# A change to a kernel

A Trainium2 kernel in Tile for eight cores. Each change is traced through the code before it is run; then its result is given, and at the end why.

## The inputs

From the reference program:

~~~python
kernel_name = 'mk_adaln_d1_jaxref_r8_2581e8'
~~~

The reference program's inputs, by name, type and shape, before any split over the cores:

~~~text
L0_attn_x: bfloat16 [16, 512, 128]
L0_attn_Wq: bfloat16 [128, 128]
L0_attn_bq: bfloat16 [128]
L0_attn_Wk: bfloat16 [128, 128]
L0_attn_bk: bfloat16 [128]
L0_attn_Wv: bfloat16 [128, 128]
L0_attn_bv: bfloat16 [128]
L0_attn_Wo: bfloat16 [128, 128]
L0_attn_bo: bfloat16 [128]
L0_attn_ln_g: bfloat16 [128]
L0_attn_ln_b: bfloat16 [128]
L0_ffn_router_w: bfloat16 [128, 8]
L0_ffn_w_in: bfloat16 [8, 128, 128]
L0_ffn_b_in: bfloat16 [8, 128]
L0_ffn_w_out: bfloat16 [8, 128, 128]
L0_ffn_b_out: bfloat16 [8, 128]
L0_c: bfloat16 [16, 128]
L0_wmod: bfloat16 [128, 768]
~~~

## The kernel

This version passes the check below. Lines that stand in the diff are not repeated here, as marked.

~~~python
# ... lines 1 to 5 stand in the diff
    get_dma_mask_from_physical,
    logical_to_physical_core_id,
)
F32 = mybir.dt.float32
BF16 = mybir.dt.bfloat16
ACT = mybir.ActivationFunctionType
ALU = mybir.AluOpType
AX = mybir.AxisListType
ENG = mybir.EngineType
N_CORES = 8
S = 2
P = 128
J = 4
JH = 2
C = 128
H = 16
D = 8
E = 8
T = J * P
EPS = 1e-5
def input_shard_spec():
    mesh = ("core_a", "core_b", "hbm")
    return {"L0_attn_x": (mesh, None, None), "L0_c": (mesh, None)}
def kernel(tc, ins, outs):
    nc = tc.nc
    out = outs[0]
    pe, act, dve, pool_e, sp = nc.tensor, nc.scalar, nc.vector, nc.gpsimd, nc.sync
# ... lines 33 to 44 stand in the diff
        cT = sb.tile([P, S], BF16, name="cT")
        wmod = sb.tile([P, 6 * C], BF16, name="wmod")
        rw = sb.tile([P, E], BF16, name="rw")
        w_in = sb.tile([P, E, C], BF16, name="w_in")
# ... lines 49 to 114 stand in the diff
            rstd = wk.tile([P, J], F32, name="rstd")
            for j in range(J):
                dve.bn_stats(out=st[:, j, :], in_=x_sb[:, s, j, :])
            for j in range(J):
                dve.bn_aggr(out=mv[:, j, :], in_=st[:, j, :])
            act.activation(out=rstd[:], in_=mv[:, :, 1], func=ACT.Ln, bias=eps[:])
            act.activation(out=rstd[:], in_=rstd[:], func=ACT.Exp, scale=-0.5)
            ln1[s] = (mv, rstd)
        def norm1(s, j, eng):
# ... lines 124 to 311 stand in the diff
            dve.reciprocal(out=rk[:], in_=st_ps[:, C : C + 1])
            stt = wk.tile([P, C], F32, name="stt")
# ... lines 314 to 375 stand in the diff
            rs = wk.tile([P, J], F32, name="rs")
# ... lines 377 to 444 stand in the diff
                me = arm.logical % N_CORES
                if me == 0:
                    cc.wait_entry_barrier(synchronizes=[])
                    for i, (s, h) in enumerate(pieces):
                        total = 0
# ... lines 450 to 456 stand in the diff
                else:
                    root = PhysicalAddress.from_phys(logical_to_physical_core_id(arm.logical - me))
                    mask_e = get_dma_mask_from_physical(arm.pa.phys, root.phys)
                    for i, (s, h) in enumerate(pieces):
                        cc.remote_dma(land[:, me, s, h * JH : (h + 1) * JH, :], y_sb[s][h][:],
                                      remote_sem=cc.sems[i], pid=root.pnc, routing_id=root.rid,
                                      dma_engine_mask=mask_e)
~~~

## The check

Each version is built for the chip and then run in the instruction-level simulator with its race detector on. The run must end, and the outputs must be finite and agree with the reference within bounds. A version can fail by a data race, a semaphore race, a deadlock, NaN or inf, wrong values, a read of memory that it has not written, or a refusal by the build. The simulator fills memory that was never written with NaN and refuses most reads of bytes that still belong to an earlier tile. Tile gives a tile its slot at its first write; tiles of one tag take their slots in the order in which the code first writes them, while other ready work may be reordered; a deadlock over slots is found when the kernel is built.

## Change 1, to the kernel above

~~~diff
--- before.py
+++ after.py
@@ -1,5 +1,4 @@
-import concourse.bass as bass
-import concourse.tile as tile
+import heapq
 from concourse import mybir
 from concourse.libnrt import (
     PhysicalAddress,
@@ -33,12 +32,15 @@
     with (
         tc.tile_pool(name="sb", bufs=1) as sb,
         tc.tile_pool(name="work", bufs=2) as wk,
-        tc.tile_pool(name="hbuf", bufs=4) as hb,
+        tc.tile_pool(name="hbuf", bufs=6) as hb,
         tc.psum_pool(name="ps", bufs=1) as ps,
     ):
-        def bank(s, i, name, shape=(P, 512), dt=F32):
-            return ps.tile(list(shape), dt, name=name, tag=f"bank{s}{i}")
-        act.preload_act_table_set("natural_log_exp_and_others")
+        def bank(at, name, shape=(P, 512), dt=F32):
+            return ps.tile(list(shape), dt, name=name, tag=f"bank{at[0]}{at[1]}")
+        def flat(ap):
+            return ap.rearrange("p j t -> p (j t)")
+        def col(n):
+            return ins[n].rearrange("(c o) -> c o", o=1)
         x_sb = sb.tile([P, S, J, C], BF16, name="x_sb")
         wnat = sb.tile([P, 4, C], BF16, name="wnat")
         colb = sb.tile([P, 16], BF16, name="colb")
@@ -49,66 +51,105 @@
         w_out = sb.tile([P, E, C], BF16, name="w_out")
         b_out = sb.tile([E, C], BF16, name="b_out")
         land = sb.tile([P, N_CORES, S, J, C], BF16, name="land")
-        x_in = ins["L0_attn_x"]
-        def col(n):
-            return ins[n].rearrange("(c o) -> c o", o=1)
-        act.dma_start(out=cT[:], in_=ins["L0_c"].rearrange("s c -> c s"))
-        sp.dma_start(out=x_sb[:, 0], in_=x_in[0].rearrange("(p j) c -> p j c", j=J))
-        act.dma_start(out=wmod[:], in_=ins["L0_wmod"][:, :])
-        sp.dma_start(out=wnat[:, 0, :], in_=ins["L0_attn_Wk"][:, :])
-        sp.dma_start(out=wnat[:, 1, :], in_=ins["L0_attn_Wq"][:, :])
-        sp.dma_start(out=x_sb[:, 1], in_=x_in[1].rearrange("(p j) c -> p j c", j=J))
-        sp.dma_start(out=wnat[:, 2, :], in_=ins["L0_attn_Wv"][:, :])
-        sp.dma_start(out=colb[:, 12:13], in_=col("L0_attn_bq"))
-        sp.dma_start(out=colb[:, 13:14], in_=col("L0_attn_bv"))
-        sp.dma_start(out=wnat[:, 3, :], in_=ins["L0_attn_Wo"][:, :])
-        sp.dma_start(out=colb[:, 10:11], in_=col("L0_attn_ln_g"))
-        sp.dma_start(out=colb[:, 11:12], in_=col("L0_attn_ln_b"))
-        sp.dma_start(out=colb[:, 14:15], in_=col("L0_attn_bo"))
-        sp.dma_start(out=w_out[:], in_=ins["L0_ffn_w_out"].rearrange("e h d -> h e d"))
-        sp.dma_start(out=w_in[:], in_=ins["L0_ffn_w_in"].rearrange("e d h -> d e h"))
-        sp.dma_start(out=rw[:], in_=ins["L0_ffn_router_w"][:, :])
-        sp.dma_start(out=colb[:, 0:8], in_=ins["L0_ffn_b_in"].rearrange("e h -> h e"))
-        sp.dma_start(out=b_out[:], in_=ins["L0_ffn_b_out"][:, :])
         ci = sb.tile([P, 2, P], BF16, name="ci")
         cmat, ident = ci[:, 0, :], ci[:, 1, :]
         eps = sb.tile([P, 1], F32, name="eps")
+        ones = sb.tile([P, S], BF16, name="ones")
         inv_c = sb.tile([P, P], BF16, name="inv_c")
         headones = sb.tile([P, H], BF16, name="headones")
+        mask = sb.tile([P, H, D], BF16, name="mask")
+        maskf = mask[:].rearrange("p h d -> p (h d)")
         spread = sb.tile([P, J, H, D], BF16, name="spread")
-        dve.memset(ident, 1.0)
-        dve.memset(eps[:], EPS)
-        dve.memset(headones[:], 1.0)
-        dve.memset(spread[:], 1.0)
-        dve.memset(inv_c[:], 1.0 / C)
-        nqm, gates, vs = [], [], []
-        for s in range(S):
-            nqm.append(sb.tile([P, P], BF16, name=f"nqm{s}"))
-            dve.memset(nqm[s][:, J * H :], 0.0)
-            vs.append(sb.tile([P, J, C + 1], BF16, name=f"v{s}"))
-            dve.memset(vs[s][:, :, C : C + 1], 1.0)
-        inv_blk = sb.tile([P, J, P], BF16, name="inv_blk")
-        dve.memset(inv_blk[:], 0.0)
-        for j in range(J):
-            dve.memset(inv_blk[:, j, 32 * j : 32 * j + 32], 1.0 / C)
         hsel = sb.tile([P, J, 2, J, H], BF16, name="hsel")
-        dve.memset(hsel[:], 0.0)
         zeros = sb.tile([P, P], BF16, name="zeros")
-        dve.memset(zeros[:], 0.0)
-        for s in range(S):
-            gates.append(sb.tile([P, J, P], BF16, name=f"gates{s}"))
-            dve.memset(gates[s][:], 0.0)
+        ident4 = ident.unsqueeze(1).to_broadcast([P, J, P])
+        zeros4 = zeros[:].unsqueeze(1).to_broadcast([P, J, P])
+        nqm = [sb.tile([P, P], BF16, name=f"nqm{s}") for s in range(S)]
+        vs = [sb.tile([P, J, C + 1], BF16, name=f"v{s}") for s in range(S)]
+        gates = [sb.tile([P, J, P], BF16, name=f"gates{s}") for s in range(S)]
         bo_s = sb.tile([P, S, C], BF16, name="bo_s")
-        dve.memset(bo_s[:], 0.0)
-        pool_e.affine_select(out=ident, in_=ident, pattern=[[-1, P]], compare_op=ALU.is_equal,
-                             fill=0.0, base=0, channel_multiplier=1)
-        pool_e.affine_select(out=headones[:], in_=headones[:], pattern=[[-D, H]], compare_op=ALU.is_ge,
-                             fill=0.0, base=0, channel_multiplier=1)
-        pool_e.affine_select(out=headones[:], in_=headones[:], pattern=[[D, H]], compare_op=ALU.is_ge,
-                             fill=0.0, base=D - 1, channel_multiplier=-1)
-        ident4 = ident.unsqueeze(1).to_broadcast([P, J, P])
         xn = [sb.tile([P, J, C], BF16, name=f"xn{s}") for s in range(S)]
+        cm = sb.tile([P, S], F32, name="cm")
+        sil = sb.tile([P, S], F32, name="sil")
+        sc = sb.tile([P, 2, S], BF16, name="sc")
+        modc = sb.tile([P, 5, S], F32, name="modc")
+        sa_c, ca_c, ga_c, sb_c, cb_c = (modc[:, i, :] for i in range(5))
+        cols = sb.tile([P, 16], F32, name="cols")
+        g_c, bq_c = cols[:, 10:11], cols[:, 12:13]
+        wT = sb.tile([P, 4, C], BF16, name="wT")
+        WK, WQ, WV, WO = (wT[:, i, :] for i in range(4))
+        bvm = sb.tile([P, C], F32, name="bvm")
+        gac = sb.tile([P, S], F32, name="gac")
+        gt = sb.tile([P, S], F32, name="gt")
+        gs = sb.tile([P, S], F32, name="gs")
+        wog = sb.tile([P, S, C], BF16, name="wog")
+        wo2 = sb.tile([P, S, 2, C], BF16, name="wo2")
+        rhsM = sb.tile([P, S, 3, C], BF16, name="rhsM")
+        bp = sb.tile([P, S], F32, name="bp")
+        xbT = sb.tile([P, S, J, P], BF16, name="xbT")
+        sgn = sb.tile([P, S, C], F32, name="sgn")
+        grow = sb.tile([P, S, C], F32, name="grow")
+        wo_s = sb.tile([P, S, E, C], BF16, name="wo_s")
+        sbb = sb.tile([P, S], BF16, name="sbb")
+        b_in_s = sb.tile([P, E, S], F32, name="b_in_s")
+        eqr = [sb.tile([P, J, P], BF16, name=f"eqr{s}") for s in range(S)]
+        mst = [sb.tile([P, 3, C], BF16, name=f"mst{s}") for s in range(S)]
+        h2T = [sb.tile([P, J, P], BF16, name=f"h2T{s}") for s in range(S)]
+        gT = [sb.tile([P, J, P], BF16, name=f"gT{s}") for s in range(S)]
+        g_sb = [sb.tile([P, E, T], BF16, name=f"g_sb{s}") for s in range(S)]
+        y_sb = [[sb.tile([P, JH, C], BF16, name=f"y{s}_{h}") for h in range(2)] for s in range(S)]
+        dst = out.rearrange("(r s) (p h j) c -> s h p r j c", s=S, h=2, j=JH)
         ln1 = [None] * S
+        def loads():
+            x_in = ins["L0_attn_x"]
+            sp.dma_start(out=x_sb[:, 0], in_=x_in[0].rearrange("(p j) c -> p j c", j=J))
+            act.dma_start(out=cT[:], in_=ins["L0_c"].rearrange("s c -> c s"))
+            act.dma_start(out=wmod[:], in_=ins["L0_wmod"][:, :])
+            sp.dma_start(out=wnat[:, 0, :], in_=ins["L0_attn_Wk"][:, :])
+            sp.dma_start(out=wnat[:, 1, :], in_=ins["L0_attn_Wq"][:, :])
+            sp.dma_start(out=x_sb[:, 1], in_=x_in[1].rearrange("(p j) c -> p j c", j=J))
+            sp.dma_start(out=colb[:, 12:13], in_=col("L0_attn_bq"))
+            sp.dma_start(out=wnat[:, 2, :], in_=ins["L0_attn_Wv"][:, :])
+            sp.dma_start(out=wnat[:, 3, :], in_=ins["L0_attn_Wo"][:, :])
+            sp.dma_start(out=colb[:, 13:14], in_=col("L0_attn_bv"))
+            sp.dma_start(out=colb[:, 10:11], in_=col("L0_attn_ln_g"))
+            sp.dma_start(out=colb[:, 11:12], in_=col("L0_attn_ln_b"))
+            sp.dma_start(out=colb[:, 14:15], in_=col("L0_attn_bo"))
+            sp.dma_start(out=w_out[:], in_=ins["L0_ffn_w_out"].rearrange("e h d -> h e d"))
+            sp.dma_start(out=b_out[:], in_=ins["L0_ffn_b_out"][:, :])
+            sp.dma_start(out=w_in[:], in_=ins["L0_ffn_w_in"].rearrange("e d h -> d e h"))
+            sp.dma_start(out=rw[:], in_=ins["L0_ffn_router_w"][:, :])
+            sp.dma_start(out=colb[:, 0:8], in_=ins["L0_ffn_b_in"].rearrange("e h -> h e"))
+        def constants():
+            dve.memset(zeros[:], 0.0)
+            dve.memset(ident, 1.0)
+            dve.memset(headones[:], 1.0)
+            dve.memset(eps[:], EPS)
+            dve.memset(ones[:], 1.0)
+            dve.memset(inv_c[:], 1.0 / C)
+            for s in range(S):
+                dve.memset(nqm[s][:, J * H :], 0.0)
+                dve.memset(vs[s][:, :, C : C + 1], 1.0)
+                dve.memset(gates[s][:], 0.0)
+            dve.memset(hsel[:], 0.0)
+            dve.memset(bo_s[:], 0.0)
+            pool_e.affine_select(out=ident, in_=ident, pattern=[[-1, P]], compare_op=ALU.is_equal,
+                                 fill=0.0, base=0, channel_multiplier=1)
+            pool_e.affine_select(out=headones[:], in_=headones[:], pattern=[[-D, H]], compare_op=ALU.is_ge,
+                                 fill=0.0, base=0, channel_multiplier=1)
+            pool_e.affine_select(out=headones[:], in_=headones[:], pattern=[[D, H]], compare_op=ALU.is_ge,
+                                 fill=0.0, base=D - 1, channel_multiplier=-1)
+            pool_e.memset(spread[:], 1.0)
+            pool_e.affine_select(out=spread[:], in_=spread[:], pattern=[[-H, J], [-1, H], [0, D]],
+                                 compare_op=ALU.is_equal, fill=0.0, base=0, channel_multiplier=1)
+            pool_e.tensor_copy(out=mask[:], in_=headones[:].unsqueeze(2).to_broadcast([P, H, D]))
+            warm_ps = bank((0, 3), "warm_ps")
+            for _ in range(10):
+                pe.matmul(warm_ps[:], lhsT=zeros[:], rhs=zeros4, start=True, stop=True)
+        def more_constants():
+            for j in range(J):
+                pool_e.tensor_copy(out=hsel[:, j, :, j, :], in_=headones[:].unsqueeze(1).to_broadcast([P, 2, H]))
+            pool_e.tensor_tensor(out=cmat, in0=ident, in1=inv_c[:], op=ALU.subtract)
         def stats1(s):
             st = wk.tile([P, J, 6], F32, name="st")
             mv = wk.tile([P, J, 2], F32, name="mv")
@@ -124,188 +165,169 @@
             mv, rstd = ln1[s]
             eng.tensor_scalar(out=xn[s][:, j, :], in0=x_sb[:, s, j, :], scalar1=mv[:, j, 0:1],
                               scalar2=rstd[:, j : j + 1], op0=ALU.subtract, op1=ALU.mult)
-        stats1(0)
-        cm = sb.tile([P, S], F32, name="cm")
-        dve.tensor_scalar(out=cm[:], in0=cT[:], scalar1=-80.0, scalar2=None, op0=ALU.max)
-        act.activation(out=cm[:], in_=cm[:], func=ACT.Exp, scale=-1.0)
-        dve.tensor_scalar(out=cm[:], in0=cm[:], scalar1=1.0, scalar2=None, op0=ALU.add)
-        dve.reciprocal(out=cm[:], in_=cm[:])
-        sil = sb.tile([P, S], F32, name="sil")
-        dve.tensor_tensor(out=sil[:], in0=cm[:], in1=cT[:], op=ALU.mult)
-        sc = sb.tile([P, 2, S], BF16, name="sc")
-        dve.tensor_copy(out=sc[:, 0, :], in_=sil[:])
-        dve.tensor_tensor(out=sc[:, 1, :], in0=sil[:], in1=sc[:, 0, :], op=ALU.subtract)
-        mod_ps = bank(1, 3, "mod_ps", (P, 5, S))
-        for blk in range(5):
-            for part in range(2):
-                pe.matmul(mod_ps[:, blk, :], lhsT=wmod[:, blk * C : (blk + 1) * C], rhs=sc[:, part, :],
-                          start=part == 0, stop=part == 1)
-        modc = sb.tile([P, 5, S], F32, name="modc")
-        dve.tensor_copy(out=modc[:], in_=mod_ps[:])
-        dve.tensor_scalar(out=modc[:, 1::3, :], in0=modc[:, 1::3, :], scalar1=1.0, scalar2=None, op0=ALU.add)
-        sa_c, ca_c, ga_c, sb_c, cb_c = (modc[:, i, :] for i in range(5))
-        for j in range(J):
-            norm1(0, j, pool_e if j == 3 else dve)
-        wT_ps = bank(1, 2, "wT_ps", (P, 4, C), BF16)
-        for i in range(3):
-            pe.transpose(wT_ps[:, i, :], wnat[:, i, :], ident)
-        wT = sb.tile([P, 4, C], BF16, name="wT")
-        act.copy(out=wT[:, 0:3, :], in_=wT_ps[:, 0:3, :])
-        WK, WQ, WV, WO = (wT[:, i, :] for i in range(4))
-        cols = sb.tile([P, 16], F32, name="cols")
-        dve.tensor_copy(out=cols[:, 10:15], in_=colb[:, 10:15])
-        g_c, lb_c, bq_c = cols[:, 10:11], cols[:, 11:12], cols[:, 12:13]
-        stats1(1)
-        for j in range(J):
-            norm1(1, j, pool_e if j >= 2 else dve)
-        pool_e.affine_select(out=spread[:], in_=spread[:], pattern=[[-H, J], [-1, H], [0, D]],
-                             compare_op=ALU.is_equal, fill=0.0, base=0, channel_multiplier=1)
-        mask = sb.tile([P, H, D], BF16, name="mask")
-        pool_e.tensor_copy(out=mask[:], in_=headones[:].unsqueeze(2).to_broadcast([P, H, D]))
-        maskf = mask[:].rearrange("p h d -> p (h d)")
-        for j in range(J):
-            pool_e.tensor_copy(out=hsel[:, j, :, j, :], in_=headones[:].unsqueeze(1).to_broadcast([P, 2, H]))
-        pool_e.tensor_tensor(out=cmat, in0=ident, in1=inv_c[:], op=ALU.subtract)
-        bv_ps = bank(1, 1, "bv_ps", (P, C))
-        pe.matmul(bv_ps[:], lhsT=colb[:, 13:14].to_broadcast([P, P]), rhs=ident, start=True, stop=True)
-        bvm = sb.tile([P, C], F32, name="bvm")
-        dve.tensor_tensor(out=bvm[:], in0=maskf, in1=bv_ps[:], op=ALU.mult)
-        prep = {}
-        def prep_wo():
-            gt = sb.tile([P, S], F32, name="gt")
+        def first_norm():
+            stats1(0)
+            dve.tensor_scalar(out=cm[:], in0=cT[:], scalar1=-80.0, scalar2=None, op0=ALU.max)
+            act.activation(out=cm[:], in_=cm[:], func=ACT.Exp, scale=-1.0)
+            act.activation(out=cm[:], in_=cm[:], func=ACT.Ln, bias=1.0)
+            act.activation(out=cm[:], in_=cm[:], func=ACT.Exp, scale=-1.0)
+            norm1(0, 3, pool_e)
+            norm1(0, 0, dve)
+            dve.tensor_tensor(out=sc[:, 0, :], in0=cm[:], in1=cT[:], op=ALU.mult)
+            dve.tensor_tensor(out=sil[:], in0=cm[:], in1=cT[:], op=ALU.mult)
+            norm1(0, 1, dve)
+            dve.tensor_tensor(out=sc[:, 1, :], in0=sil[:], in1=sc[:, 0, :], op=ALU.subtract)
+            norm1(0, 2, dve)
+        wT_ps = {}
+        def turn_weights(i0, i1, at):
+            wT_ps[i0] = bank(at, "wT_ps", (P, i1 - i0, C), BF16)
+            for i in range(i0, i1):
+                pe.transpose(wT_ps[i0][:, i - i0, :], wnat[:, i, :], ident)
+        def keep_weights(i0, i1):
+            act.copy(out=wT[:, i0:i1, :], in_=wT_ps[i0][:])
+        def modulation():
+            mod_ps = bank((1, 3), "mod_ps", (P, 5, S))
+            for blk in range(5):
+                for part in range(2):
+                    pe.matmul(mod_ps[:, blk, :], lhsT=wmod[:, blk * C : (blk + 1) * C], rhs=sc[:, part, :],
+                              start=part == 0, stop=part == 1 and blk % 3 != 1)
+                if blk % 3 == 1:
+                    pe.matmul(mod_ps[:, blk, :], lhsT=ident, rhs=ones[:], start=False, stop=True)
+            dve.tensor_copy(out=modc[:], in_=mod_ps[:])
+        def second_norm():
+            stats1(1)
+            norm1(1, 3, pool_e)
+            for j in range(3):
+                norm1(1, j, dve)
+        def masked_bv():
+            bv_ps = bank((1, 1), "bv_ps", (P, C))
+            pe.matmul(bv_ps[:], lhsT=colb[:, 13:14].to_broadcast([P, P]), rhs=ident, start=True, stop=True)
+            dve.tensor_tensor(out=bvm[:], in0=maskf, in1=bv_ps[:], op=ALU.mult)
+        def guarded_ga():
             dve.scalar_tensor_tensor(out=gt[:], in0=ga_c, scalar=-1.0, in1=ga_c, op0=ALU.mult, op1=ALU.max)
-            gs = sb.tile([P, S], F32, name="gs")
             dve.tensor_scalar(out=gs[:], in0=ga_c, scalar1=0.0, scalar2=2.0, op0=ALU.is_ge, op1=ALU.mult)
+            dve.tensor_copy(out=sbb[:], in_=sb_c)
             dve.tensor_scalar(out=gt[:], in0=gt[:], scalar1=0.25, scalar2=None, op0=ALU.max)
-            gac = sb.tile([P, S], F32, name="gac")
             dve.scalar_tensor_tensor(out=gac[:], in0=gs[:], scalar=-1.0, in1=gt[:], op0=ALU.add, op1=ALU.mult)
-            prep["gac"] = gac
-            wog = sb.tile([P, S, C], BF16, name="wog")
-            wo2 = sb.tile([P, S, 2, C], BF16, name="wo2")
-            rhsM = sb.tile([P, S, 3, C], BF16, name="rhsM")
-            wo2_ps = bank(1, 0, "wo2_ps", (P, S, 2, C))
             for s in range(S):
                 pool_e.tensor_scalar(out=wog[:, s, :], in0=wnat[:, 3, :], scalar1=gac[:, s : s + 1], scalar2=None,
                                      op0=ALU.mult)
+            for s in range(S):
                 pool_e.tensor_copy(out=rhsM[:, s, 0, :], in_=cmat)
+        def out_proj():
+            dve.tensor_copy(out=cols[:, 10:11], in_=colb[:, 10:11])
+            wo2_ps = bank((1, 3), "wo2_ps", (P, S, 2, C))
+            for s in range(S):
                 pe.matmul(wo2_ps[:, s].rearrange("p a c -> p (a c)"), lhsT=wog[:, s, :],
                           rhs=ci[:].rearrange("p a c -> p (a c)"), start=True, stop=True)
             act.activation(out=wo2[:], in_=wo2_ps[:], func=ACT.Copy, scale=g_c)
-            wo3_ps = bank(1, 1, "wo3_ps", (P, S, 2, C))
+        def out_proj_centred():
+            wo3_ps = bank((1, 3), "wo3_ps", (P, S, 2, C))
             pe.matmul(wo3_ps[:].rearrange("p s a c -> p (s a c)"), lhsT=cmat,
                       rhs=wo2[:].rearrange("p s a c -> p (s a c)"), start=True, stop=True)
             act.copy(out=rhsM[:, :, 1:3, :], in_=wo3_ps[:])
-            prep["rhsM"] = rhsM
-        def prep_x():
-            gac = prep["gac"]
-            woT_ps = bank(1, 2, "woT_ps", (P, C), BF16)
-            pe.transpose(woT_ps[:], wnat[:, 3, :], ident)
-            act.copy(out=WO, in_=woT_ps[:])
-            bp_ps = bank(1, 3, "bp_ps", (P, 1))
+        def out_bias():
+            bp_ps = bank((1, 3), "bp_ps", (P, 1))
             pe.matmul(bp_ps[:], lhsT=WO, rhs=colb[:, 11:12], start=True, stop=True)
-            bp = sb.tile([P, S], F32, name="bp")
-            dve.scalar_tensor_tensor(out=bp[:], in0=cols[:, 14:15].to_broadcast([P, S]), scalar=bp_ps[:], in1=gac[:],
+            dve.scalar_tensor_tensor(out=bp[:], in0=colb[:, 14:15].to_broadcast([P, S]), scalar=bp_ps[:], in1=gac[:],
                                      op0=ALU.add, op1=ALU.mult)
-            prep["bp"] = bp
-            prep["xbT"] = sb.tile([P, S, J, P], BF16, name="xbT")
-        def prep_xbT(s):
-            xt_ps = bank(s, 3, "xt_ps", (P, J, P), BF16)
-            for j in range(J):
-                pe.transpose(xt_ps[:, j, :], x_sb[:, s, j, :], ident)
-            act.activation(out=prep["xbT"][:, s], in_=xt_ps[:], func=ACT.Identity, bias=prep["bp"][:, s : s + 1])
-        def prep_ffn():
-            gb_ps = bank(1, 1, "gb_ps", (P, S, C))
+        xt_ps = {}
+        def turn_x(s, at):
+            xt_ps[s] = bank(at, "xt_ps", (P, J, P), BF16)
+            for j in range(J):
+                pe.transpose(xt_ps[s][:, j, :], x_sb[:, s, j, :], ident)
+        def keep_x(s):
+            act.activation(out=xbT[:, s], in_=xt_ps[s][:], func=ACT.Identity, bias=bp[:, s : s + 1])
+        def guarded_gb():
+            gb_ps = bank((1, 3), "gb_ps", (P, S, C))
             for s in range(S):
                 for part in range(2):
                     pe.matmul(gb_ps[:, s, :], lhsT=sc[:, part, s : s + 1].to_broadcast([P, P]),
                               rhs=wmod[:, 5 * C :], start=part == 0, stop=part == 1)
-            sgn = sb.tile([P, S, C], F32, name="sgn")
+            act.activation(out=grow[:], in_=gb_ps[:], func=ACT.Abs, scale=2.0)
             dve.tensor_scalar(out=sgn[:], in0=gb_ps[:], scalar1=0.0, scalar2=0.5, op0=ALU.is_ge, op1=ALU.subtract)
-            grow = sb.tile([P, S, C], F32, name="grow")
-            act.activation(out=grow[:], in_=gb_ps[:], func=ACT.Abs, scale=2.0)
             dve.scalar_tensor_tensor(out=grow[:], in0=grow[:], scalar=0.5, in1=sgn[:], op0=ALU.max, op1=ALU.mult)
-            wo_s = sb.tile([P, S, E, C], BF16, name="wo_s")
             for s in range(S):
                 pool_e.tensor_tensor(out=wo_s[:, s], in0=w_out[:],
                                      in1=grow[:, s : s + 1, :].to_broadcast([P, E, C]), op=ALU.mult)
                 pool_e.tensor_tensor(out=bo_s[0:E, s, :], in0=b_out[:], in1=grow[0:E, s, :], op=ALU.mult)
-            prep["wo_s"] = wo_s
-            sbb = sb.tile([P, S], BF16, name="sbb")
-            dve.tensor_copy(out=sbb[:], in_=sb_c)
-            bi_ps = bank(1, 2, "bi_ps", (P, E, S))
+        def hidden_bias():
+            bi_ps = bank((0, 0), "bi_ps", (P, E, S))
             for e in range(E):
                 pe.matmul(bi_ps[:, e, :], lhsT=w_in[:, e, :], rhs=sbb[:], start=True, stop=True)
-            b_in_s = sb.tile([P, E, S], F32, name="b_in_s")
-            dve.tensor_tensor(out=b_in_s[:], in0=bi_ps[:], in1=colb[:, 0:8].unsqueeze(2).to_broadcast([P, E, S]), op=ALU.add)
-            prep["sbb"], prep["b_in_s"] = sbb, b_in_s
-        eqr = [sb.tile([P, J, P], BF16, name=f"eqr{s}") for s in range(S)]
-        mst = [sb.tile([P, 3, C], BF16, name=f"mst{s}") for s in range(S)]
-        h2T = [sb.tile([P, J, P], BF16, name=f"h2T{s}") for s in range(S)]
-        gT = [sb.tile([P, J, P], BF16, name=f"gT{s}") for s in range(S)]
-        g_sb = [sb.tile([P, E, T], BF16, name=f"g_sb{s}") for s in range(S)]
-        y_sb = [[sb.tile([P, JH, C], BF16, name=f"y{s}_{h}") for h in range(2)] for s in range(S)]
-        n_ps_gates = [3, 0]
-        lasts = [None] * S
-        def flat(ap):
-            return ap.rearrange("p j t -> p (j t)")
-        def rstd_rows(s, cen_ps, i_var, i_r):
+            dve.tensor_tensor(out=b_in_s[:], in0=bi_ps[:], in1=colb[:, 0:8].unsqueeze(2).to_broadcast([P, E, S]),
+                              op=ALU.add)
+        def rstd_rows(s, cen_ps):
             sq = wk.tile([P, J, P], BF16, name="sq")
             act.activation(out=flat(sq[:]), in_=cen_ps[:], func=ACT.Square)
-            var_ps = bank(s, i_var, "var_ps", (P, P))
-            for j in range(J):
-                pe.matmul(var_ps[:], lhsT=inv_blk[:, j, :], rhs=sq[:, j, :], start=j == 0, stop=j == J - 1)
-            yield
-            lv = wk.tile([P, P], F32, name="lv")
+            yield 0.65
+            var_ps = bank((s, 3), "var_ps", (P, J))
+            for j in range(J):
+                pe.matmul(var_ps[:, j : j + 1], lhsT=sq[:, j, :], rhs=inv_c[:, 0:1], start=True, stop=True)
+            lv = wk.tile([P, J], F32, name="lv")
             act.activation(out=lv[:], in_=var_ps[:], func=ACT.Ln, bias=eps[:])
-            r = wk.tile([P, P], BF16, name="r")
+            r = wk.tile([P, J], BF16, name="r")
             act.activation(out=r[:], in_=lv[:], func=ACT.Exp, scale=-0.5)
-            r_ps = bank(s, i_r, "r_ps", (P, J, P))
-            for j in range(J):
-                pe.matmul(r_ps[:, j, :], lhsT=ident[:, 32 * j : 32 * j + 1].to_broadcast([P, P]), rhs=r[:],
-                          start=True, stop=True)
+            yield 0.75
+            r_ps = bank((s, 0), "r_ps", (P, J, P), BF16)
+            for j in range(J):
+                pe.transpose(r_ps[:, j, :], r[:, j : j + 1].to_broadcast([P, P]), ident)
             yield r_ps
         def chain(s):
-            t_ps = bank(s, 0, "t_ps", (P, J, P), BF16)
+            t_ps = bank((s, 0), "t_ps", (P, J, P), BF16)
             for j in range(J):
                 pe.transpose(t_ps[:, j, :], xn[s][:, j, :], ident)
             hT = wk.tile([P, J, P], BF16, name="hT")
             act.activation(out=hT[:], in_=t_ps[:], func=ACT.Identity, bias=sa_c[:, s : s + 1], scale=ca_c[:, s : s + 1])
-            yield
-            q_ps = bank(s, 2, "q_ps")
+            yield 0.6
+            q_ps = bank((s, 2), "q_ps")
             pe.matmul(q_ps[:], lhsT=colb[:, 12:13].to_broadcast([P, P]), rhs=ident4, start=True, stop=False)
-            kT_ps = bank(s, 1, "kT_ps")
+            yield 0.5
+            kT_ps = bank((s, 1), "kT_ps")
             pe.matmul(kT_ps[:], lhsT=WK, rhs=hT[:], start=True, stop=True)
-            for j in range(J):
-                pe.matmul(q_ps[:, j * C : (j + 1) * C], lhsT=hT[:, j, :], rhs=WQ, start=False, stop=j == J - 1)
             nkm = wk.tile([P, 1], BF16, name="nkm")
             dve.tensor_reduce(out=nkm[:], in_=kT_ps[:], axis=AX.X, op=ALU.max, negate=True)
+            for j in range(J):
+                pe.matmul(q_ps[:, j * C : (j + 1) * C], lhsT=hT[:, j, :], rhs=WQ, start=False, stop=j == J - 1)
+            yield 0.4
             dve.tensor_reduce(out=nqm[s][:, 0 : J * H], in_=q_ps[:].rearrange("p (g d) -> p g d", d=D), axis=AX.X,
                               op=ALU.max, negate=True)
-            v_ps = bank(s, 3, "v_ps")
-            for j in range(J):
-                pe.matmul(v_ps[:, j * C : (j + 1) * C], lhsT=hT[:, j, :], rhs=WV, start=True, stop=True)
-            act.copy(out=vs[s][:, :, 0:C], in_=v_ps[:].rearrange("p (j c) -> p j c", j=J))
-            yield
-            k_ps = bank(s, 0, "k_ps")
-            pe.matmul(k_ps[:], lhsT=zeros[:], rhs=ident4, start=True, stop=False)
+            k_ps = bank((s, 0), "k_ps")
+            pe.matmul(k_ps[:], lhsT=zeros[:], rhs=zeros4, start=True, stop=False)
             for j in range(J):
                 pe.matmul(k_ps[:, j * C : (j + 1) * C], lhsT=hT[:, j, :], rhs=WK, start=False, stop=False)
+            yield 0.6
             pe.matmul(k_ps[:], lhsT=nkm[:].to_broadcast([P, P]), rhs=ident4, start=False, stop=True)
             ek = wk.tile([P, J, C], BF16, name="ek")
             act.activation(out=ek[:], in_=k_ps[:], func=ACT.Exp)
-            qT_ps = bank(s, 1, "qT_ps")
+            qT_ps = bank((s, 1), "qT_ps")
             pe.matmul(qT_ps[:], lhsT=WQ, rhs=hT[:], start=True, stop=False)
-            nqT_ps = bank(s, 2, "nqT_ps", (P, P), BF16)
+            yield 0.6
+            nqT_ps = bank((s, 3), "nqT_ps", (P, P), BF16)
             pe.transpose(nqT_ps[:], nqm[s][:], ident)
             nqT = wk.tile([P, P], BF16, name="nqT")
             dve.tensor_copy(out=nqT[:], in_=nqT_ps[:])
+            yield 0.3
             for j in range(J):
                 pe.matmul(qT_ps[:, j * P : (j + 1) * P], lhsT=spread[:, j].rearrange("k h d -> k (h d)"), rhs=nqT[:],
                           start=False, stop=j == J - 1)
-            yield
+            v_ps = bank((s, 2), "v_ps")
+            for j in range(J):
+                pe.matmul(v_ps[:, j * C : (j + 1) * C], lhsT=hT[:, j, :], rhs=WV, start=True, stop=True)
             eqT = wk.tile([P, J, P], BF16, name="eqT")
             act.activation(out=eqT[:], in_=qT_ps[:], func=ACT.Exp, bias=bq_c)
-            st_ps = bank(s, 3, "st_ps", (P, C + 1))
+            act.copy(out=vs[s][:, :, 0:C], in_=v_ps[:].rearrange("p (j c) -> p j c", j=J))
+            yield 0.9
+            den_ps = bank((s, 2), "den_ps", (P, P))
+            for j in range(J):
+                pe.matmul(den_ps[:], lhsT=hsel[:, j].rearrange("p a j h -> p (a j h)"), rhs=eqT[:, j, :],
+                          start=j == 0, stop=j == J - 1)
+            ld = wk.tile([P, P], F32, name="ld")
+            act.activation(out=ld[:], in_=den_ps[:], func=ACT.Ln)
+            rd = wk.tile([P, P], BF16, name="rd")
+            act.activation(out=rd[:], in_=ld[:], func=ACT.Exp, scale=-1.0)
+            yield 0.2
+            st_ps = bank((s, 3), "st_ps", (P, C + 1))
             for j in range(J):
                 pe.matmul(st_ps[:], lhsT=ek[:, j, :], rhs=vs[s][:, j, :], start=j == 0, stop=j == J - 1)
             rk = wk.tile([P, 1], F32, name="rk")
@@ -314,62 +336,66 @@
             dve.scalar_tensor_tensor(out=stt[:], in0=st_ps[:, 0:C], scalar=rk[:], in1=maskf, op0=ALU.mult, op1=ALU.mult)
             state = wk.tile([P, C], BF16, name="state")
             dve.tensor_tensor(out=state[:], in0=stt[:], in1=bvm[:], op=ALU.add)
-            yield
-            den_ps = bank(s, 2, "den_ps", (P, P))
-            for j in range(J):
-                pe.matmul(den_ps[:], lhsT=hsel[:, j].rearrange("p a j h -> p (a j h)"), rhs=eqT[:, j, :],
-                          start=j == 0, stop=j == J - 1)
-            ld = wk.tile([P, P], F32, name="ld")
-            act.activation(out=ld[:], in_=den_ps[:], func=ACT.Ln)
-            rd = wk.tile([P, P], BF16, name="rd")
-            act.activation(out=rd[:], in_=ld[:], func=ACT.Exp, scale=-1.0)
-            sT_ps = bank(s, 3, "sT_ps", (P, C), BF16)
+            yield 0.6
+            sT_ps = bank((s, 3), "sT_ps", (P, C), BF16)
             pe.transpose(sT_ps[:], state[:], ident)
             sT = wk.tile([P, C], BF16, name="sT")
             dve.tensor_copy(out=sT[:], in_=sT_ps[:])
-            yield
-            rd_ps = bank(s, 0, "rd_ps", (P, J, P))
+            yield 0.4
+            rd_ps = bank((s, 0), "rd_ps", (P, J, P))
             for j in range(J):
                 pe.matmul(rd_ps[:, j, :], lhsT=spread[:, j].rearrange("k h d -> k (h d)"), rhs=rd[:], start=True, stop=True)
-            m_ps = bank(s, 1, "m_ps", (P, 3 * C))
-            pe.matmul(m_ps[:], lhsT=sT[:], rhs=prep["rhsM"][:, s].rearrange("p a c -> p (a c)"), start=True, stop=True)
-            act.copy(out=mst[s][:].rearrange("p a c -> p (a c)"), in_=m_ps[:])
             eqn = wk.tile([P, J, P], BF16, name="eqn")
             dve.tensor_tensor(out=eqn[:], in0=eqT[:], in1=rd_ps[:], op=ALU.mult)
-            yield
-            oc_ps = bank(s, 2, "oc_ps")
+            m_ps = bank((s, 1), "m_ps", (P, 3 * C))
+            pe.matmul(m_ps[:], lhsT=sT[:], rhs=rhsM[:, s].rearrange("p a c -> p (a c)"), start=True, stop=True)
+            act.copy(out=mst[s][:].rearrange("p a c -> p (a c)"), in_=m_ps[:])
+            yield 1.0
+            oc_ps = bank((s, 2), "oc_ps")
             pe.matmul(oc_ps[:], lhsT=mst[s][:, 0, :], rhs=eqn[:], start=True, stop=True)
-            for r_ps in rstd_rows(s, oc_ps, 3, 0):
-                yield
+            xc_ps = bank((s, 1), "xc_ps")
+            pe.matmul(xc_ps[:], lhsT=cmat, rhs=xbT[:, s], start=True, stop=False)
+            for r_ps in rstd_rows(s, oc_ps):
+                if isinstance(r_ps, float):
+                    yield r_ps
             dve.tensor_tensor(out=eqr[s][:], in0=eqn[:], in1=r_ps[:], op=ALU.mult)
-            xc_ps = bank(s, 1, "xc_ps")
-            pe.matmul(xc_ps[:], lhsT=cmat, rhs=prep["xbT"][:, s], start=True, stop=False)
+            yield 0.7
             pe.matmul(xc_ps[:], lhsT=mst[s][:, 1, :], rhs=eqr[s][:], start=False, stop=True)
-            yield
-            first = True
-            for r_ps in rstd_rows(s, xc_ps, 3, 0):
-                if first:
+            xc = None
+            for r_ps in rstd_rows(s, xc_ps):
+                if xc is None:
                     xc = wk.tile([P, J, P], BF16, name="xc")
                     act.activation(out=flat(xc[:]), in_=xc_ps[:], func=ACT.Copy, scale=cb_c[:, s : s + 1])
-                    first = False
-                yield
+                if isinstance(r_ps, float):
+                    yield r_ps
+            if s == S - 1:
+                act.preload_act_table_set("gelu_apprx_tanh_and_others")
             dve.tensor_tensor(out=h2T[s][:], in0=xc[:], in1=r_ps[:], op=ALU.mult)
-            l_ps = bank(s, 2, "l_ps", (P, J, E))
-            pe.matmul(l_ps[:], lhsT=prep["sbb"][:, s : s + 1].to_broadcast([P, P]),
+            yield 0.6
+            l_ps = bank((s, 2), "l_ps", (P, J, E))
+            pe.matmul(l_ps[:], lhsT=sbb[:, s : s + 1].to_broadcast([P, P]),
                       rhs=rw[:].unsqueeze(1).to_broadcast([P, J, E]), start=True, stop=False)
             for j in range(J):
                 pe.matmul(l_ps[:, j, :], lhsT=h2T[s][:, j, :], rhs=rw[:], start=False, stop=j == J - 1)
-            yield
             top = wk.tile([P, J, 8], F32, name="top")
             for j in range(J):
                 dve.max(out=top[:, j, :], in_=l_ps[:, j, :])
             d = wk.tile([P, J, E], F32, name="d")
             dve.tensor_tensor(out=d[:], in0=l_ps[:], in1=top[:, :, 0:1].to_broadcast([P, J, E]), op=ALU.subtract)
-            ex = wk.tile([P, J, E], F32, name="ex")
-            lasts[s] = act.activation(out=ex[:], in_=d[:], func=ACT.Exp)
             sel = wk.tile([P, J, E], F32, name="sel")
             dve.tensor_tensor(out=sel[:], in0=l_ps[:], in1=top[:, :, 1:2].to_broadcast([P, J, E]), op=ALU.is_ge)
-            yield
+            yield 0.7
+            ex = wk.tile([P, J, E], F32, name="ex")
+            if s == S - 1:
+                th = wk.tile([P, J, E], F32, name="th")
+                act.activation(out=th[:], in_=d[:], func=ACT.Tanh, scale=0.5)
+                yield 0.2
+                dve.tensor_scalar(out=ex[:], in0=th[:], scalar1=-1.0, scalar2=1.0, op0=ALU.mult, op1=ALU.add)
+                dve.reciprocal(out=ex[:], in_=ex[:])
+                dve.scalar_tensor_tensor(out=ex[:], in0=th[:], scalar=1.0, in1=ex[:], op0=ALU.add, op1=ALU.mult)
+            else:
+                act.activation(out=ex[:], in_=d[:], func=ACT.Exp)
+                yield 0.2
             sm = wk.tile([P, J], F32, name="sm")
             dve.tensor_reduce(out=sm[:], in_=ex[:], axis=AX.X, op=ALU.add)
             dve.tensor_tensor(out=sel[:], in0=sel[:], in1=ex[:], op=ALU.mult)
@@ -377,68 +403,121 @@
             dve.reciprocal(out=rs[:], in_=sm[:])
             dve.tensor_tensor(out=gates[s][:, :, 0:E], in0=sel[:], in1=rs[:].unsqueeze(2).to_broadcast([P, J, E]),
                               op=ALU.mult)
-            gT_ps = bank(s, 2, "gT_ps", (P, J, P), BF16)
+            yield 0.9
+            gT_ps = bank((s, 2), "gT_ps", (P, J, P), BF16)
             for j in range(J):
                 pe.transpose(gT_ps[:, j, :], gates[s][:, j, :], ident)
             dve.tensor_copy(out=gT[s][:], in_=gT_ps[:])
-            for e in range(n_ps_gates[s], E):
+            for e in range(n_pe_gates[s], E):
                 sp.dma_start(out=g_sb[s][:, e, :], in_=flat(gT[s][e : e + 1]).unsqueeze(1).to_broadcast([1, P, T]))
-            yield
-        gelus = []
-        def moe(s):
-            xbT, wo_s, b_in_s = prep["xbT"], prep["wo_s"], prep["b_in_s"]
-            y_ps = bank(s, 3, "y_ps", (P, J, C))
-            pe.matmul(y_ps[:], lhsT=zeros[:], rhs=ident4, start=True, stop=False)
-            for j in range(J):
-                pe.matmul(y_ps[:, j, :], lhsT=xbT[:, s, j, :], rhs=ident, start=False, stop=False)
-                pe.matmul(y_ps[:, j, :], lhsT=eqr[s][:, j, :], rhs=mst[s][:, 2, :], start=False, stop=False)
-                pe.matmul(y_ps[:, j, :], lhsT=gT[s][:, j, :], rhs=bo_s[:, s, :], start=False, stop=False)
-            hs = {}
-            def hidden(e):
-                if e < E:
-                    h_ps = bank(s, e % 2, "h_ps")
-                    pe.matmul(h_ps[:], lhsT=w_in[:, e, :], rhs=h2T[s][:], start=True, stop=True)
-                    hs[e] = h_ps
-            hidden(0)
-            hidden(1)
-            for e in range(E):
-                h = hb.tile([P, J, P], BF16, name="h")
-                ge = act.activation(out=flat(h[:]), in_=hs[e][:], func=ACT.Gelu_apprx_tanh, bias=b_in_s[:, e, s : s + 1])
-                gelus.append(ge)
-                hg = hb.tile([P, J, P], BF16, name="hg")
-                if e < n_ps_gates[s]:
-                    g_ps = bank(s, 2, "g_ps")
-                    pe.matmul(g_ps[:], lhsT=ident[:, e : e + 1].to_broadcast([P, P]), rhs=gT[s][:], start=True, stop=True)
-                    dve.tensor_tensor(out=flat(hg[:]), in0=flat(h[:]), in1=g_ps[:], op=ALU.mult)
+            yield 0.0
+        n_pe_gates = [4, 0]
+        g_banks = [(0, 2), (1, 1)]
+        h_banks = [(0, 0), (0, 1), (1, 0)]
+        h_ps, hs, g_ps, hgs, halves = {}, {}, {}, {}, {}
+        def y_of(s, j):
+            if s == S - 1:
+                return halves[s][j // JH][:, j % JH, :]
+            return halves[s][0][:, j, :]
+        def y_start(s):
+            if s == S - 1:
+                halves[s] = [bank((s, 3), "ya_ps", (P, JH, C)), bank((s, 2), "yb_ps", (P, JH, C))]
+            else:
+                halves[s] = [bank((s, 3), "y_ps", (P, J, C))]
+            for y in halves[s]:
+                n = y.shape[1]
+                pe.matmul(y[:], lhsT=zeros[:], rhs=zeros[:].unsqueeze(1).to_broadcast([P, n, C]), start=True, stop=False)
+            for j in range(J):
+                pe.matmul(y_of(s, j), lhsT=xbT[:, s, j, :], rhs=ident, start=False, stop=False)
+                pe.matmul(y_of(s, j), lhsT=eqr[s][:, j, :], rhs=mst[s][:, 2, :], start=False, stop=False)
+        def y_bias(s):
+            for j in range(J):
+                pe.matmul(y_of(s, j), lhsT=gT[s][:, j, :], rhs=bo_s[:, s, :], start=False, stop=False)
+        def hidden(i):
+            s, e = divmod(i, E)
+            h_ps[i] = bank(h_banks[i % len(h_banks)], "h_ps")
+            pe.matmul(h_ps[i][:], lhsT=w_in[:, e, :], rhs=h2T[s][:], start=True, stop=True)
+        def gelu(i):
+            s, e = divmod(i, E)
+            hs[i] = hb.tile([P, J, P], BF16, name="h")
+            act.activation(out=flat(hs[i][:]), in_=h_ps[i][:], func=ACT.Gelu_apprx_tanh, bias=b_in_s[:, e, s : s + 1])
+        def gate_rows(i):
+            s, e = divmod(i, E)
+            if e % 2 == 0:
+                g_ps[i // 2] = bank(g_banks[i // 2 % 2], "g_ps", (P, 2, J, P), BF16)
+            for j in range(J):
+                pe.transpose(g_ps[i // 2][:, e % 2, j, :], gates[s][:, j, e : e + 1].to_broadcast([P, P]), ident)
+        def gate(i):
+            s, e = divmod(i, E)
+            hgs[i] = hb.tile([P, J, P], BF16, name="hg")
+            g = g_ps[i // 2][:, e % 2].rearrange("p j t -> p (j t)") if e < n_pe_gates[s] else g_sb[s][:, e, :]
+            dve.tensor_tensor(out=flat(hgs[i][:]), in0=flat(hs[i][:]), in1=g, op=ALU.mult)
+        def y_add(i):
+            s, e = divmod(i, E)
+            for j in range(J):
+                last = j == J - 1 or (s == S - 1 and j == JH - 1)
+                pe.matmul(y_of(s, j), lhsT=hgs[i][:, j, :], rhs=wo_s[:, s, e, :], start=False, stop=e == E - 1 and last)
+        def y_out(s):
+            a, b = halves[s] if s == S - 1 else (halves[s][0][:, 0:JH, :], halves[s][0][:, JH:, :])
+            act.copy(out=y_sb[s][0][:], in_=a[:])
+            dve.tensor_copy(out=y_sb[s][1][:], in_=b[:])
+            for h in range(2):
+                (act if s == S - 1 else sp).dma_start(out=dst[s, h][:, 0], in_=y_sb[s][h][:])
+        plan = []
+        def at(t, fn, *args):
+            heapq.heappush(plan, (t, len(plan), fn, args))
+        turn = [0]
+        def step(t, gen):
+            dt = next(gen, None)
+            if dt is not None:
+                turn[0] += 1
+                heapq.heappush(plan, (t + dt, 1000 + turn[0], step, (None, gen)))
+        at(0.0, loads)
+        at(0.1, constants)
+        at(3.0, first_norm)
+        at(3.5, turn_weights, 0, 2, (1, 2))
+        at(3.6, keep_weights, 0, 2)
+        at(3.7, more_constants)
+        at(4.6, modulation)
+        at(5.9, turn_weights, 2, 4, (1, 2))
+        at(6.2, keep_weights, 2, 4)
+        at(6.3, lambda: dve.tensor_copy(out=cols[:, 12:13], in_=colb[:, 12:13]))
+        at(6.4, second_norm)
+        at(6.7, guarded_ga)
+        at(5.8, guarded_gb)
+        at(7.0, masked_bv)
+        at(8.2, out_bias)
+        at(8.3, turn_x, 0, (0, 0))
+        at(8.6, out_proj)
+        at(8.9, keep_x, 0)
+        at(9.5, out_proj_centred)
+        at(10.5, turn_x, 1, (1, 0))
+        at(10.9, keep_x, 1)
+        at(11.45, hidden_bias)
+        at(5.3, step, None, chain(0))
+        at(7.6, step, None, chain(1))
+        at(20.0, y_start, 0)
+        at(20.4, y_bias, 0)
+        at(23.5, y_start, 1)
+        at(23.6, y_bias, 1)
+        M0, PER = 19.2, 0.58
+        for i in range(S * E):
+            at(M0 + PER * i - (0.3 if i < 3 else 1.0), hidden, i)
+            at(M0 + PER * i, gelu, i)
+            if i % E < n_pe_gates[i // E]:
+                at(M0 + PER * i + 0.35, gate_rows, i)
+            at(M0 + PER * i + 0.9, gate, i)
+            at(M0 + PER * i + 1.3, y_add, i)
+        for s in range(S):
+            at(M0 + PER * (s + 1) * E + 1.2, y_out, s)
+        act.preload_act_table_set("natural_log_exp_and_others")
+        with tc.manual_schedule():
+            while plan:
+                t, _, fn, args = heapq.heappop(plan)
+                if fn is step:
+                    step(t, args[1])
                 else:
-                    dve.tensor_tensor(out=flat(hg[:]), in0=flat(h[:]), in1=g_sb[s][:, e, :], op=ALU.mult)
-                hidden(e + 2)
-                for j in range(J):
-                    pe.matmul(y_ps[:, j, :], lhsT=hg[:, j, :], rhs=wo_s[:, s, e, :], start=False,
-                              stop=e == E - 1 and j == J - 1)
-                yield
-            act.copy(out=y_sb[s][0][:], in_=y_ps[:, 0:JH, :])
-            dve.tensor_copy(out=y_sb[s][1][:], in_=y_ps[:, JH:, :])
-            yield
-        extra = {1: prep_wo, 3: prep_x, 4: lambda: prep_xbT(0), 5: prep_ffn, 6: lambda: prep_xbT(1)}
-        chains = [chain(0), chain(1)]
-        live = [True, True]
-        k = 0
-        while any(live):
-            for s in range(S):
-                if live[s] and k >= s:
-                    live[s] = next(chains[s], "end") != "end"
-                if s == 0 and k in extra:
-                    extra[k]()
-            k += 1
-        for s in range(S):
-            for _ in moe(s):
-                pass
-        for ge in gelus:
-            tc.add_manual_dep(ge.ins, lasts[-1].ins.name,
-                              mybir.DependencyInfo(mybir.DependencyClass.NoSync, mybir.DependencyReason.DATA),
-                              reason="one table switch")
-        dst = out.rearrange("(r s) (p h j) c -> s h p r j c", s=S, h=2, j=JH)
+                    fn(*args)
         pieces = [(s, h) for s in range(S) for h in range(2)]
         with tc.collective(replica_groups=[list(range(N_CORES))], shared_outs=[land[:]], sems=len(pieces)) as cc:
             for arm in tc.SwitchCoreId([ENG.Pool, ENG.SP], n=128):
@@ -450,7 +529,6 @@
                         for r in range(1, N_CORES):
                             src_phys = logical_to_physical_core_id(arm.logical + r)
                             total += bin(get_dma_mask_from_physical(src_phys, arm.pa.phys)).count("1")
-                        sp.dma_start(out=dst[s, h][:, 0], in_=y_sb[s][h][:])
                         zone = land[:, 1:, s, h * JH : (h + 1) * JH, :]
                         cc.wait_inc(cc.sems[i], total, acquire=[zone])
                         sp.dma_start(out=dst[s, h][:, 1:], in_=zone)
~~~

### Trace

1. Hunks in order.
- Imports: `bass` and `tile` leave, `heapq` enters.
- Pools: `hbuf` grows from 4 to 6 bufs; `bank` takes a pair, with the same eight tags `bank00` to `bank13`.
- All `sb` tiles move to the top; `inv_blk` goes and `ones` comes.
- Loads, constants, norms and preparation become functions.
- The sigmoid becomes Exp, Ln, Exp; the "+1" of the modulation becomes a matmul.
- `rstd_rows`: variance is [P,J], and `r_ps` is a bf16 transpose.
- `chain` yields delays; sample 1 builds its softmax from Tanh.
- The expert part becomes six functions over i = 0..15, three h banks and two gate banks.
- A heap fixes the order under `tc.manual_schedule()`.
- The store of `dst[s, h][:, 0]` leaves the root's arm and runs on every core.

2. Names. No shown line still uses `bass.` or `tile.`; `lb_c`, `prep` and `inv_blk` have no remaining reader. The parameter `at` of `bank`, `turn_weights` and `turn_x` is local, so the later function `at` does not disturb it. Heap entries carry unique second fields (below 1000 at registration, above 1000 for steps), so functions are never compared. `step(t, args[1])` receives the generator.

3. Times of chain 0, from 5.3: t_ps 5.3, q_ps 5.9, kT_ps 6.4, k_ps 6.8, ek and qT_ps 7.4, nqT_ps 8.0, v_ps 8.3, den_ps 9.2, st_ps 9.4, sT_ps 10.0, rd_ps and m_ps 10.4, oc_ps and xc_ps 11.4, var_ps 12.05, r_ps 12.8, xc end 13.5, var_ps 14.15, r_ps 14.9, l_ps 15.5, ex 16.2, gates 16.4, gT_ps 17.3. Chain 1 adds 2.3 and ends with its extra 0.2 for Tanh already matched by the other branch: gates 18.7, gT_ps 19.6.

4. Is any preparation read before it is written in this order? `modc` is written at 4.6 and read by `hT` at 5.3. WK and WQ are kept at 3.6 and read at 6.4; WV and WO at 6.2, read at 8.3 and 8.2. `cols[:, 12:13]` at 6.3 precedes `eqT` at 8.3. `xn[1]` at 6.4 precedes 7.6. `gac` at 6.7 precedes 8.2; `bp` at 8.2 precedes `keep_x` at 8.9 and 10.9. `cmat` at 3.7 precedes `rhsM` at 6.7. `bvm` at 7.0 precedes 9.4. `rhsM[:, :, 1:3]` at 9.5 precedes m_ps at 10.4. `xbT` at 8.9 and 10.9 precedes `xc_ps` at 11.4 and 13.7. `sbb` at 6.7 precedes 11.45. Every read has its writer.

5. Does a bank get a new tile before the old one's last read? Tag order follows the heap.
- bank00: t 5.3, k 6.8 (read 7.4), xt 8.3 (read 8.9), rd 10.4 (read at once), bi 11.45 (read at once), r 12.8, r 14.9, h from 18.9.
- bank01: kT 6.4, qT 7.4 (read 8.3), m 10.4, xc 11.4 (read to 13.5), h(1) 19.48.
- bank02: q 5.9 (read 6.8), v 8.3, den 9.2, oc 11.4, l 15.5, gT 17.3, g_ps 19.55.
- bank03: warm, nqT 8.0, st 9.4, sT 10.0, var twice, y_ps 20.0.
- bank10: t 7.6, k 9.1 (read 9.7), xt 10.5 (read 10.9), rd 12.7, r 15.1, r 17.2, h(2) 20.06.
- bank11: bv 7.0, kT 8.7, qT 9.7 (read 10.6), m 12.7, xc 13.7 to 15.8, g_ps 20.71.
- bank12: wT 3.5 and 5.9 (read 6.2), q 8.2, v 10.6, den 11.5, oc 13.7, l 17.8, gT 19.6, yb 23.5.
- bank13: mod 4.6, gb 5.8, bp 8.2, wo2 8.6, wo3 9.5, nqT 10.3, st, sT, var 14.35 and 16.45, ya 23.5.
Each old tile's readers are emitted first, so no slot cycle forms.

6. Open accumulation groups. `xc_ps` stays open from 11.4 to 13.5; did `hidden_bias` at 11.45 share its bank? It takes (0,0), so no other start clears its bits. y_ps is alone in bank03 from 20.0. `ya_ps` and `yb_ps` have separate banks, each opened by a full zero matmul. mod_ps finishes each block before the next block's start; the Trainium skill's PSUM page says a start clears bits over the bank, not data, so earlier blocks survive.

7. Experts. hidden(0) 18.9, gelu(0) 19.2, hidden(1) 19.48, hidden(3) 19.94, hidden(2) 20.06. hidden(3) reuses bank00 after gelu(0). For i≥3, hidden(i) stands 0.74 after gelu(i-3) and 1.0 before gelu(i). Last: hidden(15) 26.9, gelu(15) 27.9.

8. Gate rows: i=0 at 19.55, gate(0) 20.1, gate_rows(1) 20.13, gate(1) 20.68. The second half is written after the first is read, in the same tile, and Tile serializes one bank between engines. [P,2,4,128] bf16 is 2048 bytes, one bank. `gates` broadcast and transposed gives the token row on all partitions. Even, dense 2-byte runs satisfy the transpose rule on that page. `n_pe_gates` 4 makes the DMA cover 4..7; sample 1 takes 0..7 at 19.6, before gate(8) at 24.74.

9. Output order: y_start(0) 20.0, y_bias 20.4, y_add(0) 20.5, y_add(7) 24.56, y_out(0) 25.04; y_start(1) 23.5, y_add(8) 25.14, y_add(15) 29.2, y_out(1) 29.68. Stops fall on j=3, and also on j=1 for the split sample. Values hold.

10. Work slots, two per tag. sq: 11.4, 13.5, 13.7, 15.8, with reads at 12.05, 14.15, 14.35 and 16.45. The third needs the first's read at 12.05, the fourth the second's at 14.15; both hold. r reads end at 12.8 and 14.9 before the third (14.35) and fourth (16.45) writes. h and hg with six slots: gelu(6) is 3.48 after gelu(0), whose reader comes at 0.9.

11. Arithmetic. exp(-ln(1+e^-x)) is the sigmoid, with e^80 finite in fp32. (1+th)/(1-th) with th = tanh(d/2) is e^d; d ≤ 0 keeps the denominator at least 1. `sq[:, j, :]` as lhsT with a 1/C column gives token variance, and its transpose broadcast equals the old rows. `ident` times `ones` adds 1 to blocks 1 and 4, the old `1::3`.

12. Operands. No Pool instruction touches PSUM; every VectorE instruction has one PSUM tensor input at most. `bias=1.0` on Ln is an immediate, which the ScalarE page allows; whether the builder needs a stored constant is not visible. The gelu table preload at 17.2 follows the last Ln and Exp, at 16.45.

13. The local store now runs on all eight cores. Does `out` on another core collide with the root's? The printed code gathers through remote DMAs into `land`, which suggests one `out` per core; rows written by other cores are then extra. On the root, `[:, 0]` and `[:, 1:]` are disjoint, and y_sb is written before both readers. The collective's counts are unchanged, since no increment moved.

14. Space: hbuf adds 4 KiB, `inv_blk` frees 1 KiB, and the other changes are small; the SBUF limit is not near.

15. Weighing. No read precedes its write, no bank is retaken early, and no group is cleared while open. The riskiest access is the unconditional `dst[s, h][:, 0]` store, closed only by `out` being private to a core; next is h(3) on bank00, closed by gelu(0) at 19.2. The forecast is a pass.

Verdict before the run: it passes the check (chance of passing: 83 in 100).

### Result

The version passed the check.

## Why change 1 passed

A near version deadlocked:

~~~text
concourse.bass_interp.DeadlockException: Deadlock detected!
Tile wo2_ps_400 (needed by I-401, InstMatmult from kernel.py::221) is waiting for a slot of tag 'bank10' of pool 'ps' (bufs=1); all of that tag's slots are held by k_ps_393.
If the tiles on a line above must be live at the same time, raise bufs= for their tag or give some of them another tag.
Core 0, ins I-402, InstMatmult from kernel.py::221 deadlocked waiting for instruction I-401, InstMatmult from kernel.py::221 to start in instruction I-402
Core 0, ins I-403, InstActivation from kernel.py::223 deadlocked waiting for instruction I-401, InstMatmult from kernel.py::221 to complete in instruction I-403
[cut]
~~~

From that version to this one (the hunks that bear on the fault; 6 others are left out):

~~~diff
--- before.py
+++ after.py
@@ -217,5 +217,5 @@
         def out_proj():
             dve.tensor_copy(out=cols[:, 10:11], in_=colb[:, 10:11])
-            wo2_ps = bank((1, 0), "wo2_ps", (P, S, 2, C))
+            wo2_ps = bank((1, 3), "wo2_ps", (P, S, 2, C))
             for s in range(S):
                 pe.matmul(wo2_ps[:, s].rearrange("p a c -> p (a c)"), lhsT=wog[:, s, :],
@@ -223,10 +223,10 @@
             act.activation(out=wo2[:], in_=wo2_ps[:], func=ACT.Copy, scale=g_c)
         def out_proj_centred():
-            wo3_ps = bank((1, 0), "wo3_ps", (P, S, 2, C))
+            wo3_ps = bank((1, 3), "wo3_ps", (P, S, 2, C))
             pe.matmul(wo3_ps[:].rearrange("p s a c -> p (s a c)"), lhsT=cmat,
                       rhs=wo2[:].rearrange("p s a c -> p (s a c)"), start=True, stop=True)
             act.copy(out=rhsM[:, :, 1:3, :], in_=wo3_ps[:])
         def out_bias():
-            bp_ps = bank((0, 2), "bp_ps", (P, 1))
+            bp_ps = bank((1, 3), "bp_ps", (P, 1))
             pe.matmul(bp_ps[:], lhsT=WO, rhs=colb[:, 11:12], start=True, stop=True)
             dve.scalar_tensor_tensor(out=bp[:], in0=colb[:, 14:15].to_broadcast([P, S]), scalar=bp_ps[:], in1=gac[:],
@@ -485,14 +485,14 @@
         at(6.4, second_norm)
         at(6.7, guarded_ga)
-        at(8.2, masked_bv)
-        at(8.6, guarded_gb)
-        at(9.2, out_proj)
-        at(10.4, out_proj_centred)
-        at(11.5, out_bias)
-        at(11.8, turn_x, 0, (0, 3))
-        at(11.9, keep_x, 0)
-        at(12.8, hidden_bias)
-        at(13.2, turn_x, 1, (1, 3))
-        at(13.3, keep_x, 1)
+        at(5.8, guarded_gb)
+        at(7.0, masked_bv)
+        at(8.2, out_bias)
+        at(8.3, turn_x, 0, (0, 0))
+        at(8.6, out_proj)
+        at(8.9, keep_x, 0)
+        at(9.5, out_proj_centred)
+        at(10.5, turn_x, 1, (1, 0))
+        at(10.9, keep_x, 1)
+        at(11.45, hidden_bias)
         at(5.3, step, None, chain(0))
         at(7.6, step, None, chain(1))
~~~

It could most easily have broken on sample 1's `bank10`. By the heap, `k_ps` is first written at 9.1, but its closing matmul and its reader `act.activation(out=ek[:], in_=k_ps[:], func=ACT.Exp)` come after `yield 0.6`, at 9.7. With one buffer per bank tag and a fixed emission order, any other tile of that tag first written in between waits on work queued behind it.

The near version did that. There `at(9.2, out_proj)` wrote `wo2_ps` in `bank((1, 0), ...)`. The message names the pair: `wo2_ps_400` waits for `bank10`, "held by k_ps_393". Sample 1 is implied by the tag.

Here `wo2_ps` and `wo3_ps` take `bank((1, 3), ...)`, at 8.6 and 9.5. That tag runs mod 4.6, gb 5.8, bp 8.2, wo2 8.6, wo3 9.5, then `nqT_ps` 10.3, each read before the next. The time alone would not do: `wo3_ps` at 9.5 in bank10 would again fall between 9.1 and 9.7 (not run). `bank10` next goes to `turn_x` at 10.5, after the Exp.

The rule, that a slot is held until its tile's last use, here a read, comes from Tile's slot handling; the message names the holder. The deadlock is found at build, so no program reaches a chip.

The trace in hindsight. Step 5 decided it: its line "k 9.1 (read 9.7), xt 10.5 (read 10.9)" for bank10, with the bank13 list, is the very ordering the near version broke, and step 3's times recount correctly.

Step 1 is false in "six functions over i = 0..15": five take i (`hidden`, `gelu`, `gate_rows`, `gate`, `y_add`), and `gate_rows` is scheduled only for i = 0..3. Nothing rested on that.

Step 12 left open whether `bias=1.0` builds; the pass settles that it does. Step 13 inferred that each core has its own `out`; the pass shows no race reported on that store, though the printed lines do not state where `out` lives.

To carry over. When a hand-fixed order interleaves a generator with other functions over single-buffer PSUM tags, list for each tag every first write and last read in emission order, and check that no other tile of that tag is first written between a tile's opening matmul and its reader across a yield.
